# A change to a kernel

A Trainium2 kernel in Tile for eight cores. Each change is traced through the code before it is run; then its result is given, and at the end why.

## The inputs

From the reference program:

~~~python
kernel_name = 'mk_adaln_d1_jaxref_r8_f9d887'
~~~

The reference program's inputs, by name, type and shape, before any split over the cores:

~~~text
L0_attn_x: bfloat16 [4, 1024, 256]
L0_attn_Wq: bfloat16 [256, 256]
L0_attn_Wk: bfloat16 [256, 64]
L0_attn_Wv: bfloat16 [256, 64]
L0_attn_Wout: bfloat16 [256, 256]
L0_ffn_gate_w: bfloat16 [64, 256]
L0_ffn_gate_bias: bfloat16 [64]
L0_ffn_w1: bfloat16 [64, 64, 256]
L0_ffn_w2: bfloat16 [64, 256, 64]
L0_ffn_shared_up: bfloat16 [256, 256]
L0_ffn_shared_down: bfloat16 [256, 256]
L0_c: bfloat16 [4, 256]
L0_wmod: bfloat16 [256, 1536]
~~~

## The kernel

This version passes the check below.

~~~python
import numpy as np
from contextlib import ExitStack
import concourse.bass as bass
import concourse.tile as tile
from concourse import mybir
from ml_dtypes import bfloat16 as npbf16
BF = mybir.dt.bfloat16
F32 = mybir.dt.float32
ACT = mybir.ActivationFunctionType
ALU = mybir.AluOpType
def input_shard_spec():
    return {
        "L0_attn_x": (("core_a", "core_b"), None, None),
        "L0_c": (("core_a", "core_b"), None),
    }
def _consts():
    ident = np.eye(128, dtype=np.float32)
    rot = np.zeros((128, 128), np.float32)
    sel = np.zeros((128, 128), np.float32)
    e16 = np.zeros((128, 128), np.float32)
    for kh in range(4):
        o = 32 * kh
        for d in range(8):
            rot[o + d + 8, o + d] = -1.0
            rot[o + d, o + d + 8] = 1.0
        sel[o + 16, kh] = 1.0
        e16[0, o + 16] = 1.0
    frac = np.arange(0, 16, 2, dtype=np.float32) / np.float32(16)
    ts = np.float32(10000.0) ** frac
    ang = np.arange(1024, dtype=np.float32)[:, None] * (np.float32(1.0) / ts)[None, :]
    cs = np.zeros((128, 2, 1024), np.float32)
    for kh in range(4):
        for d in range(16):
            cs[32 * kh + d, 0] = np.cos(ang[:, d % 8])
            cs[32 * kh + d, 1] = np.sin(ang[:, d % 8])
        cs[32 * kh + 16, 0] = 1.0
    cs2 = np.stack([cs, np.concatenate([cs[:, :, 512:], cs[:, :, :512]], axis=2)], axis=0)
    aug = np.arange(128) % 32 == 16
    onesk = np.ones((128, 128), np.float32)
    onesk[aug, :] = 0.0
    onesk[:, aug] = 0.0
    pack = np.concatenate([ident, rot, sel, e16, onesk], axis=1).astype(npbf16)
    epsc = np.zeros((128, 7), np.float32)
    epsc[:, 0] = 1e-5
    epsc[:, 1] = 1e-6
    epsc[:, 2] = np.where(aug, 1.0, 1e-6)
    epsc[:, 3] = np.where((np.arange(128) // 32) % 2 == 0, 0.0, -30000.0)
    epsc[:, 4] = np.where((np.arange(128) // 32) % 2 == 1, 0.0, -30000.0)
    epsc[:, 5] = (np.arange(128) // 32) % 2 == 0
    epsc[:, 6] = (np.arange(128) // 32) % 2 == 1
    ex = np.zeros((64, 32, 2, 64), np.float32)
    for e in range(64):
        ex[e, e % 32, e // 32, :] = 1.0
    return ident, pack, cs2.reshape(2 * 128, 2048).astype(npbf16), epsc, ex.reshape(64, 4096).astype(npbf16)
def kernel(tc, ins, outs):
    nc = tc.nc
    P = 128
    x, c_in = ins["L0_attn_x"], ins["L0_c"]
    out = outs[0]
    ident_np, pack_np, cs_np, eps_np, ex_np = _consts()
    ident32_d = nc.inline_tensor(ident_np, name="ident32")
    pack_d = nc.inline_tensor(pack_np, name="packc")
    cs_d = nc.inline_tensor(cs_np, name="cossin")
    eps_d = nc.inline_tensor(eps_np, name="epsc")
    ex_d = nc.inline_tensor(ex_np, name="expand")
    E = mybir.EngineType
    nc.scalar.preload_act_table_set("natural_log_exp_and_others")
    pid = nc.sync.partition_id()
    half = pid % 2
    with ExitStack() as es:
        cp = es.enter_context(tc.tile_pool(name="const", bufs=1))
        wk = es.enter_context(tc.tile_pool(name="work", bufs=2))
        pp = es.enter_context(tc.tile_pool(name="probs", bufs=4))
        dr = es.enter_context(tc.tile_pool(name="dram", bufs=2, space=bass.MemoryType.DRAM))
        psS = es.enter_context(tc.psum_pool(name="psS", bufs=2))
        psA = es.enter_context(tc.psum_pool(name="psA", bufs=1))
        psH = es.enter_context(tc.psum_pool(name="psH", bufs=1))
        psY = es.enter_context(tc.psum_pool(name="psY", bufs=1))
        psM = es.enter_context(tc.psum_pool(name="psM", bufs=1))
        bank = {"a": psA, "h": psH, "y": psY, "m": psM}
        def ps(tag, shape, dt, name):
            return bank[tag].tile(shape, dt, name=name, tag=tag)
        es.enter_context(tc.manual_schedule(engines={E.PE, E.Activation, E.DVE, E.Pool, E.SP}))
        mm = nc.tensor.matmul
        cT = cp.tile([P, 2], BF, name="cT")
        with nc.allow_non_contiguous_dma(reason="tiny"):
            nc.scalar.dma_start(out=cT[:], in_=c_in[0, :].rearrange("(k p) -> p k", p=P))
        wmod = cp.tile([P, 2, 1536], BF, name="wmod")
        wmv = ins["L0_wmod"].rearrange("(k p) m -> p k m", p=P)
        nc.scalar.dma_start(out=wmod[:, :, 0:512], in_=wmv[:, :, 0:512])
        eps = cp.tile([P, 7], F32, name="eps")
        nc.scalar.dma_start(out=eps[:], in_=eps_d[:, :])
        xt = cp.tile([P, 8, 256], BF, name="xt")
        nc.sync.dma_start(out=xt[:, 0:4, :], in_=x[0, bass.ds(half * 512, 512), :].rearrange("(t p) c -> p t c", p=P))
        nc.sync.dma_start(out=xt[:, 4:8, :], in_=x[0, bass.ds((1 - half) * 512, 512), :].rearrange("(t p) c -> p t c", p=P))
        pack = cp.tile([P, 640], BF, name="pack")
        nc.sync.dma_start(out=pack[:], in_=pack_d[:, :])
        ident, rot, sel, e16, onesk = (pack[:, 128 * i : 128 * i + 128] for i in range(5))
        wkv = cp.tile([P, 2, 2, 64], BF, name="wkv")
        nc.sync.dma_start(out=wkv[:, :, 0, :], in_=ins["L0_attn_Wk"].rearrange("(k p) m -> p k m", p=P))
        wqn = cp.tile([P, 2, 256], BF, name="wqn")
        nc.sync.dma_start(out=wqn[:], in_=ins["L0_attn_Wq"].rearrange("(k p) m -> p k m", p=P))
        cs = cp.tile([P, 2, 1024], BF, name="cs")
        nc.sync.dma_start(out=cs[:].rearrange("p a b -> p (a b)"), in_=cs_d[bass.ds(half * 128, 128), :])
        nc.sync.dma_start(out=wkv[:, :, 1, :], in_=ins["L0_attn_Wv"].rearrange("(k p) m -> p k m", p=P))
        nc.sync.dma_start(out=wmod[:, :, 512:1536], in_=wmv[:, :, 512:1536])
        wo = cp.tile([P, 4, 256], BF, name="wo")
        wo_v = ins["L0_attn_Wout"].rearrange("(kh g d) c -> kh d g c", kh=4, g=4)
        ones = cp.tile([P, 512], BF, name="ones")
        nc.vector.memset(ones[:], 1.0)
        wt_ = psS.tile([P, 2, 512], F32, name="warmup", tag="s")
        def warm(n, w=None):
            for _ in range(n):
                mm(wt_[:, 0, :] if w is None else w, lhsT=ones[:, 0:128], rhs=ones[:], start=True, stop=True)
        wkp = cp.tile([P, 2, 2, 4, 32], BF, name="wkp")
        nc.vector.memset(wkp[:], 0.0)
        wq = cp.tile([P, 2, 2, 4, 4, 32], BF, name="wq")
        nc.vector.memset(wq[:], 0.0)
        nc.vector.memset(wo[:], 0.0)
        va = cp.tile([P, 8, 4, 32], BF, name="va")
        nc.gpsimd.memset(va[:], 1.0)
        for kh in range(4):
            nc.sync.dma_start(out=wo[32 * kh : 32 * kh + 16, :, :], in_=wo_v[kh])
        w2n = [wk.tile([P, 32, 128], BF, name=f"w2n{i}", tag="sqb") for i in range(2)]
        w2v = ins["L0_ffn_w2"].rearrange("e (p t) i -> p e (t i)", t=2)
        for q in range(4):
            nc.sync.dma_start(out=w2n[q // 2][:, 16 * (q % 2) : 16 * (q % 2) + 16, :], in_=w2v[:, 16 * q : 16 * q + 16, :])
        ident32 = cp.tile([P, 128], F32, name="ident32")
        nc.sync.dma_start(out=ident32[:], in_=ident32_d[:, :])
        bias = cp.tile([P, 64], BF, name="bias")
        nc.sync.dma_start(out=bias[:], in_=ins["L0_ffn_gate_bias"][:].partition_broadcast(P))
        w1T = cp.tile([P, 2, 34 * 128], BF, name="w1T")
        w2T = cp.tile([P, 34, 2, 128], BF, name="w2T")
        gwT = cp.tile([P, 2, 64], BF, name="gwT")
        sdT = cp.tile([P, 2, 256], BF, name="sdT")
        nc.sync.dma_start_transpose(out=gwT[:], in_=ins["L0_ffn_gate_w"][:, :])
        w1f = ins["L0_ffn_w1"].rearrange("e i h -> (e i) h")
        for q in range(4):
            nc.sync.dma_start_transpose(out=w1T[:, :, q * 1024 : (q + 1) * 1024], in_=w1f[q * 1024 : (q + 1) * 1024, :])
        nc.sync.dma_start_transpose(out=w1T[:, :, 4096:4352], in_=ins["L0_ffn_shared_up"][:, :])
        nc.sync.dma_start_transpose(out=sdT[:], in_=ins["L0_ffn_shared_down"][:, :])
        ex = cp.tile([64, 32, 128], BF, name="ex")
        nc.sync.dma_start(out=ex[:].rearrange("p a b -> p (a b)"), in_=ex_d[:, :])
        wkv_k = wkv[:, :, 0, :].rearrange("p k (h d) -> p k h d", h=4)
        nc.gpsimd.tensor_copy(wkp[:, :, 0, :, 0:16], wkv_k)
        nc.gpsimd.tensor_copy(wkp[:, :, 1, :, 8:16], wkv_k[:, :, :, 0:8])
        nc.gpsimd.tensor_scalar(wkp[:, :, 1, :, 0:8], wkv_k[:, :, :, 8:16], -1.0, None, op0=ALU.mult)
        sce = cp.tile([P, 2], F32, name="sce")
        nc.scalar.activation(sce[:], cT[:], ACT.Exp, scale=-1.0)
        wqv = [wqn[:, k, :].rearrange("p (h g d) -> p g h d", h=4, g=4) for k in range(2)]
        for k in range(2):
            nc.scalar.copy(wq[:, k, 0, :, :, 0:16], wqv[k])
            nc.gpsimd.tensor_copy(wq[:, k, 1, :, :, 8:16], wqv[k][:, :, :, 0:8])
            nc.gpsimd.tensor_scalar(wq[:, k, 1, :, :, 0:8], wqv[k][:, :, :, 8:16], -1.0, None, op0=ALU.mult)
        sc = cp.tile([P, 2], BF, name="sc")
        modc = cp.tile([P, 8], F32, name="modc")
        gg = cp.tile([P, 2, 256], F32, name="gg")
        wog = cp.tile([P, 4, 256], BF, name="wog")
        def modcols(lo, cols, tag):
            mps = ps(tag, [P, 4], F32, "mps")
            for j, cb_ in enumerate(cols):
                for k in range(2):
                    mm(mps[:, j : j + 1], lhsT=wmod[:, k, cb_ * 128 : cb_ * 128 + 128], rhs=sc[:, k : k + 1], start=(k == 0), stop=(k == 1))
            return lambda: (
                nc.vector.tensor_copy(modc[:, lo : lo + 2], mps[:, 0:2]),
                nc.vector.tensor_scalar(modc[:, lo + 2 : lo + 4], mps[:, 2:4], 1.0, None, op0=ALU.add),
            )
        st = cp.tile([P, 8, 6], F32, name="st")
        mv = cp.tile([P, 8, 2], F32, name="mv")
        rs = cp.tile([P, 8], F32, name="rs")
        xn = wk.tile([P, 8, 256], BF, name="xn", tag="w2r", bufs=3)
        hT = cp.tile([P, 2, 1024], BF, name="hT")
        kTh = [cp.tile([P, 1024], BF, name=f"kT{i}") for i in range(2)]
        def k_fin(i, t1, ri, lo):
            nc.vector.tensor_tensor(kTh[i][:, lo : lo + 512], t1[:, 0, :], ri[:], op=ALU.mult)
        qT = cp.tile([P, 4, 4, 128], BF, name="qT")
        def bn(t):
            nc.vector.bn_stats(st[:, t, :], xt[:, t, :])
        def ag(t):
            nc.vector.bn_aggr(mv[:, t, :], st[:, t, :])
        def rstd(hf):
            s_ = slice(hf * 4, hf * 4 + 4)
            nc.scalar.activation(rs[:, s_], mv[:, s_, 1], ACT.Ln, bias=eps[:, 0:1])
            nc.scalar.activation(rs[:, s_], rs[:, s_], ACT.Exp, scale=-0.5)
        def xnorm(u, eng):
            eng.tensor_scalar(xn[:, u, :], xt[:, u, :], mv[:, u, 0:1], rs[:, u : u + 1], op0=ALU.subtract, op1=ALU.mult)
        def transposes(hf, k, tag):
            tp = ps(tag, [P, 512], BF, "tp")
            for t in range(4):
                nc.tensor.transpose(tp[:, t * 128 : t * 128 + 128], xn[:, hf * 4 + t, k * 128 : k * 128 + 128], ident)
            return tp
        def hT_dve(hf, k, tp):
            nc.vector.tensor_scalar(hT[:, k, hf * 512 : hf * 512 + 512], tp[:], modc[:, 2 + k : 3 + k], modc[:, k : k + 1], op0=ALU.mult, op1=ALU.add)
        def hT_act(hf, k, tp):
            nc.scalar.activation(hT[:, k, hf * 512 : hf * 512 + 512], tp[:], ACT.Identity, scale=modc[:, 2 + k : 3 + k], bias=modc[:, k : k + 1])
        def kproj(hf, rt, dst):
            if rt == 0:
                mm(dst, lhsT=e16, rhs=ones[:], start=True, stop=False)
            for k in range(2):
                mm(dst, lhsT=wkp[:, k, rt, :, :].rearrange("p h d -> p (h d)"), rhs=hT[:, k, hf * 512 : hf * 512 + 512], start=(k == 0 and rt == 1), stop=(k == 1))
        def vproj(hf, tag):
            vp = ps(tag, [P, 4, 64], F32, "vp")
            for t in range(4):
                for k in range(2):
                    mm(vp[:, t, :], lhsT=hT[:, k, hf * 512 + t * 128 : hf * 512 + t * 128 + 128], rhs=wkv[:, k, 1, :], start=(k == 0), stop=(k == 1))
            return vp
        def v_evac(hf, vp):
            nc.vector.tensor_copy(va[:, hf * 4 : hf * 4 + 4, :, 0:16], vp[:].rearrange("p t (h d) -> p t h d", h=4))
        def rope_mults(nm, plain, rotd, n, w, tok0, pool_t2):
            t1 = wk.tile([P, n, w], BF, name="t1" + nm, tag="t1")
            t2 = wk.tile([P, n, w], BF, name="t2" + nm, tag="t2")
            csb = [cs[:, i, tok0 : tok0 + w].unsqueeze(1).broadcast_to([P, n, w]) for i in range(2)]
            (nc.gpsimd if pool_t2 else nc.vector).tensor_tensor(t2[:], rotd.rearrange("p (n w) -> p n w", n=n), csb[1], op=ALU.mult)
            nc.vector.tensor_tensor(t1[:], plain.rearrange("p (n w) -> p n w", n=n), csb[0], op=ALU.mult)
            return t1, t2
        def rope_sum(t1, t2, eng=None):
            (eng or nc.vector).tensor_tensor(t1[:], t1[:], t2[:], op=ALU.add)
        def sumsq(sq, n, tag, w):
            ss = ps(tag, [P, w], F32, "ss")
            for g in range(n):
                mm(ss[:], lhsT=onesk, rhs=sq[:, g * w : g * w + w], start=(g == 0), stop=(g == n - 1))
            return ss
        def rinv_ln(ss, w, dim):
            ri = wk.tile([P, w], F32, name="ri", tag=f"ri{w}")
            nc.scalar.activation(ri[:], ss[:], ACT.Ln, scale=1.0 / dim, bias=eps[:, 2:3])
            return ri
        def rinv_exp(ri, w, off=None):
            rib = wk.tile([P, w], BF, name="rib", tag=f"rib{w}")
            nc.scalar.activation(rib[:], ri[:], ACT.Exp, scale=-0.5, bias=0.0 if off is None else eps[:, 3 + off : 4 + off])
            return rib
        s_tiles, p_tiles, av_tiles = {}, {}, {}
        def S(n):
            if n >= 64:
                return
            c, kb, hp = n // 16, (n % 16) // 2, n % 2
            s = psS.tile([P, 2, 512], F32, name="s", tag="s")
            for h2 in range(2):
                o = 64 * h2
                mm(s[:, h2, :], lhsT=kTh[hp][o : o + 64, kb * 128 : kb * 128 + 128], rhs=qT[o : o + 64, c, :, :].rearrange("p g t -> p (g t)"), start=True, stop=True)
            s_tiles[n] = s
        def EXP(n):
            hp = n % 2
            if hp == 0:
                p_tiles[n // 2] = pp.tile([P, 4, 512], BF, name="pt", tag="pt")
            pt = p_tiles[n // 2]
            nc.scalar.activation(pt[:, 2 * hp : 2 * hp + 2, :], s_tiles.pop(n)[:], ACT.Exp, scale=0.25)
        def AV(kk):
            c, kb = kk // 8, kk % 8
            if kb == 0:
                av_tiles[c] = ps("a", [P, 512], F32, "av")
            av, pt = av_tiles[c], p_tiles.pop(kk)
            for kh in range(4):
                mm(av[32 * kh : 32 * kh + 32, :], lhsT=va[:, kb, kh, :], rhs=pt[:, 2 * (kh % 2) + kh // 2, :], start=(kb == 0), stop=(kb == 7), tile_position=(0, 32 * kh))
        x1s, x2bs, st_ = {}, {}, {}
        def c_avs(c):
            avs = wk.tile([P, 4, 128], BF, name="avs", tag="avs")
            nc.vector.tensor_copy(avs[:].rearrange("p g t -> p (g t)"), av_tiles.pop(c)[:])
            st_["avs"] = avs
        def c_dn(c):
            avs = st_["avs"]
            dn = ps("m", [P, 4, 4], F32, "dn")
            for g in range(4):
                mm(dn[:, g, :], lhsT=avs[:, g, :], rhs=sel[:, 0:4], start=True, stop=True)
            rec = wk.tile([P, 4, 4], F32, name="rec", tag="rec")
            nc.vector.reciprocal(rec[:], dn[:])
            recb = wk.tile([P, 4, 4, 32], BF, name="recb", tag="recb")
            nc.vector.tensor_copy(recb[:], rec[:].unsqueeze(3).broadcast_to([P, 4, 4, 32]))
            st_["recb"] = recb
        def c_db(c):
            avs, recb = st_["avs"], st_["recb"]
            db = ps("m", [P, 4, 128], F32, "db")
            for g in range(4):
                mm(db[:, g, :], lhsT=recb[:, g, :, :].rearrange("p a b -> p (a b)"), rhs=ident, start=True, stop=True)
            enc = wk.tile([P, 4, 128], BF, name="enc", tag="enc")
            nc.vector.tensor_tensor(enc[:], avs[:], db[:], op=ALU.mult)
            st_["enc"] = enc
        def c_ap(c):
            enc = st_["enc"]
            ap = ps("m", [P, 256], F32, "ap")
            for g in range(4):
                mm(ap[:], lhsT=enc[:, g, :], rhs=wog[:, g, :], start=(g == 0), stop=(g == 3))
            x1 = wk.tile([P, 256], F32, name="x1", tag="x1", bufs=3)
            nc.vector.tensor_tensor(x1[:], ap[:], xt[:, c, :], op=ALU.add)
            x1s[c] = x1
            st2 = wk.tile([P, 6], F32, name="st2", tag="st2")
            mv2 = wk.tile([P, 2], F32, name="mv2", tag="mv2")
            nc.vector.bn_stats(st2[:], x1[:])
            nc.vector.bn_aggr(mv2[:], st2[:])
            st_["mv2"] = mv2
        def c_rs(c):
            r2s = wk.tile([P, 1], F32, name="r2s", tag="r2s")
            nc.scalar.activation(r2s[:], st_["mv2"][:, 1:2], ACT.Ln, bias=eps[:, 0:1])
            nc.scalar.activation(r2s[:], r2s[:], ACT.Exp, scale=-0.5)
            st_["r2s"] = r2s
        def c_x2(c):
            x2 = wk.tile([P, 256], F32, name="x2", tag="x2", bufs=1)
            nc.vector.tensor_scalar(x2[:], x1s[c][:], st_["mv2"][:, 0:1], st_["r2s"][:], op0=ALU.subtract, op1=ALU.mult)
            st_["x2"] = x2
        def c_tp2(c):
            x2 = st_["x2"]
            tp = ps("m", [P, 2, 128], F32, "tp2")
            for k in range(2):
                nc.tensor.transpose(tp[:, k, :], x2[:, k * 128 : k * 128 + 128], ident32[:])
            x2f = wk.tile([P, 2, 128], F32, name="x2f", tag="x2f", bufs=1)
            x2b = wk.tile([P, 2, 128], BF, name="x2b", tag="x2b")
            for k in range(2):
                if c == 3 and k == 1:
                    nc.scalar.activation(x2f[:, k, :], tp[:, k, :], ACT.Identity, scale=modc[:, 6 + k : 7 + k], bias=modc[:, 4 + k : 5 + k])
                else:
                    nc.vector.tensor_scalar(x2f[:, k, :], tp[:, k, :], modc[:, 6 + k : 7 + k], modc[:, 4 + k : 5 + k], op0=ALU.mult, op1=ALU.add)
            nc.vector.tensor_copy(x2b[:], x2f[:])
            x2bs[c] = x2b
            st_["x2f"] = x2f
        gw32 = cp.tile([P, 2, 64], F32, name="gw32")
        def c_lg(c):
            x2f = st_["x2f"]
            lg = ps("m", [P, 64], F32, "lg")
            for k in range(2):
                mm(lg[:], lhsT=x2f[:, k, :], rhs=gw32[:, k, :], start=(k == 0), stop=(k == 1))
            st_["lg"] = lg
        def c_sg(c):
            scr = wk.tile([P, 64], F32, name="scr", tag="scr")
            nc.scalar.activation(scr[:], st_["lg"][:], ACT.Exp, scale=-1.0)
            st_["scr"] = scr
        def c_r1(c):
            scr = st_["scr"]
            nc.vector.tensor_scalar(scr[:], scr[:], 1.0, None, op0=ALU.add)
            nc.vector.reciprocal(scr[:], scr[:])
            sb = wk.tile([P, 64], F32, name="sb", tag="sb")
            nc.vector.tensor_tensor(sb[:], scr[:], bias[:], op=ALU.add)
            st_["sb"] = sb
        def c_r2(c):
            sb = st_["sb"]
            t8 = wk.tile([P, 8, 8], F32, name="t8", tag="t8")
            for g in range(8):
                nc.vector.max(t8[:, g, :], sb[:, g * 8 : g * 8 + 8])
            gs = wk.tile([P, 8], F32, name="gs", tag="gs")
            nc.vector.tensor_tensor(gs[:], t8[:, :, 0], t8[:, :, 1], op=ALU.add)
            gm = wk.tile([P, 8], F32, name="gm", tag="gm")
            nc.vector.max(gm[:], gs[:])
            msk = wk.tile([P, 8], F32, name="msk", tag="msk")
            nc.vector.tensor_scalar(msk[:], gs[:], gm[:, 3:4], -1e30, op0=ALU.is_lt, op1=ALU.mult)
            st_["msk"] = msk
        def c_r3(c):
            sb, msk, scr = st_["sb"], st_["msk"], st_["scr"]
            mk = wk.tile([P, 64], F32, name="mk", tag="mk")
            nc.vector.tensor_tensor(mk[:].rearrange("p (g e) -> p g e", g=8), sb[:].rearrange("p (g e) -> p g e", g=8), msk[:].unsqueeze(2).broadcast_to([P, 8, 8]), op=ALU.add)
            m8 = wk.tile([P, 8], F32, name="m8", tag="m8")
            nc.vector.max(m8[:], mk[:])
            wd = wk.tile([P, 2, 32], BF, name="wd", tag="wd")
            sm = wk.tile([P, 1], F32, name="sm", tag="sm", bufs=3)
            nc.vector.scalar_tensor_tensor(wd[:].rearrange("p t i -> p i t"), mk[:].rearrange("p (i t) -> p i t", t=2), m8[:, 5:6], scr[:].rearrange("p (i t) -> p i t", t=2), op0=ALU.is_ge, op1=ALU.mult, accum_out=sm[:])
            st_["wd"] = wd
            sms[c] = sm
        sms = {}
        def c_sm(c):
            sm = sms[c]
            nc.vector.tensor_scalar(sm[:], sm[:], 1e-20, 0.4, op0=ALU.add, op1=ALU.mult)
            nc.vector.reciprocal(sm[:], sm[:])
        wbs = {}
        def c_wt(c):
            wtp = ps("m", [64, 128], BF, "wtp")
            nc.tensor.transpose(wtp[:], st_["wd"][:].rearrange("p t i -> p (t i)"), ident)
            wts = wk.tile([64, 128], BF, name="wts", tag="wts")
            nc.vector.tensor_copy(wts[:], wtp[:])
            st_["wts"] = wts
            if c < 3:
                wdr = dr.tile([64, 128], BF, name="wdr", tag="wdr")
                nc.sync.dma_start(out=wdr[:], in_=wts[:])
                wb = wk.tile([P, 32, 128], BF, name="wb", tag="sqb")
                for q in range(2):
                    for t in range(2):
                        nc.sync.dma_start(
                            out=wb[64 * t : 64 * t + 64, 16 * q : 16 * q + 16, :].rearrange("p i k -> p (i k)"),
                            in_=wdr[32 * t + 16 * q : 32 * t + 16 * q + 16, :].rearrange("i k -> (i k)").partition_broadcast(64),
                        )
                wbs[c] = wb
        sqs, ys = {}, {}
        GR = [8, 0, 1, 2, 3, 4, 5, 6, 7]
        def mm1(c, h, j, blk):
            for k in range(2):
                mm(h[:, j, :], lhsT=w1T[:, k, blk * 128 : blk * 128 + 128], rhs=x2bs[c][:, k, :], start=(k == 0), stop=(k == 1))
        def e_up(c, i, act=False):
            b4 = GR[i]
            nb = 4 if b4 < 8 else 2
            h = ps("h" if i % 2 == 1 or (i == 8 and c < 2) else "m", [P, 4, 128], F32, "h")
            for j in range(nb):
                mm1(c, h, j, b4 * 4 + j)
            u = wk.tile([P, 4, 128], BF, name="u", tag="u", bufs=5)
            if act:
                nc.scalar.activation(u[:, 0:nb, :], h[:, 0:nb, :], ACT.Relu)
            else:
                nc.vector.tensor_scalar(u[:, 0:nb, :], h[:, 0:nb, :], 0.0, None, op0=ALU.max)
            sq = wk.tile([P, 4, 128], BF, name="sq", tag="sq", bufs=14)
            if act and i % 2 == 1:
                nc.scalar.activation(sq[:, 0:nb, :], u[:, 0:nb, :], ACT.Square)
            else:
                (nc.vector if i % 2 == 1 else nc.gpsimd).tensor_tensor(sq[:, 0:nb, :], u[:, 0:nb, :], u[:, 0:nb, :], op=ALU.mult)
            sqs[c, i] = sq
        def e_w(c, i, eng=None):
            b4 = GR[i]
            if b4 < 8:
                sq = sqs[c, i]
                (eng or nc.vector).tensor_tensor(sq[:], sq[:], wbs[c][:, b4 * 4 : b4 * 4 + 4, :], op=ALU.mult)
        def e_mm2(y, r2, j, blk, first, last):
            mm(y, lhsT=r2[:, j, :], rhs=w2T[:, blk, :, :].rearrange("p t h -> p (t h)"), start=first, stop=last)
        gg1 = gg[:, 1, :].rearrange("p (h t) -> p h t", t=2)
        def e_down(c, i):
            b4 = GR[i]
            if i == 0:
                ys[c] = ps("y", [P, 2, 256], F32, "y")
                for j in range(2):
                    e_mm2(ys[c][:, 1, :], sqs[c, i], j, b4 * 4 + j, j == 0, j == 1)
            else:
                for j in range(4):
                    e_mm2(ys[c][:, 0, :], sqs[c, i], j, b4 * 4 + j, i == 1 and j == 0, i == 8 and j == 3)
        def e_base(c):
            t = wk.tile([P, 256], F32, name="yb", tag="yb")
            nc.vector.tensor_tensor(t[:].rearrange("p (h t) -> p h t", t=2), ys[c][:, 1, :].rearrange("p (t h) -> p h t", t=2), gg1, op=ALU.mult)
            (nc.vector if c == 3 else nc.gpsimd).tensor_tensor(t[:], t[:], x1s[c][:], op=ALU.add)
            ys[c, "b"] = t
        oall = cp.tile([P, 4, 256], BF, name="oall")
        every = [cp.tile([P, 8, 256], BF, name=f"every{c}") for c in range(4)]
        hold = {}
        def open_cc():
            hold["cc"] = es.enter_context(tc.collective(replica_groups=[list(range(8))], shared_outs=[e[:] for e in every], sems=4))
        def e_out(c):
            cc = hold["cc"]
            yo = wk.tile([P, 256], F32, name="yo", tag="yo", bufs=1)
            nc.vector.scalar_tensor_tensor(yo[:].rearrange("p (h t) -> p h t", t=2), ys[c][:, 0, :].rearrange("p (t h) -> p h t", t=2), sms[c][:], gg1, op0=ALU.mult, op1=ALU.mult)
            nc.vector.tensor_tensor(oall[:, c, :], yo[:], ys[c, "b"][:], op=ALU.add)
            hold[c] = cc.remote_dma_broadcast_einops(every[c][:], oall[:, c, :], remote_sem=cc.sems[c], repeat="R p f -> S p R f")
        def e_store(c):
            cc = hold["cc"]
            cc.wait_inc(cc.sems[c], hold[c], acquire=[every[c][:]])
            for b in range(2):
                (nc.sync if b == 0 or c < 3 else nc.scalar).dma_start(
                    out=out[2 * b : 2 * b + 2].rearrange("b (r t p) c -> t p (b r) c", p=P, r=2)[c],
                    in_=every[c][:, 4 * b : 4 * b + 4, :],
                )
        w2e = [w[:].rearrange("p (b e) (t i) -> p b t e i", e=2, t=2) for w in w2n]
        def w2_arrange(b4):
            w2r = wk.tile([P, 8, 2, 2, 64], BF, name="w2r", tag="w2r", bufs=3)
            o = 8 * b4 % 16
            for t in range(2):
                nc.gpsimd.tensor_copy(w2r[:, :, t, :, :], w2e[b4 // 2][:, o : o + 8, t, :, :])
            st_["w2r", b4] = w2r
        def w2_step(b4, tag):
            tp = ps(tag, [P, 4, 2, 128], BF, "tpw")
            for bb in range(4):
                for t in range(2):
                    mm(tp[:, bb, t, :], lhsT=st_["w2r", b4 // 2][:, (b4 % 2) * 4 + bb, t, :, :].rearrange("p e i -> p (e i)"), rhs=ident, start=True, stop=True, is_transpose=True)
            nc.vector.tensor_copy(w2T[:, b4 * 4 : b4 * 4 + 4, :, :], tp[:])
        def q_proj(c):
            qp = ps("h", [P, 4, 128], F32, "qp")
            for g in range(4):
                for k in range(2):
                    mm(qp[:, g, :], lhsT=wq[:, k, 0, g, :, :].rearrange("p h d -> p (h d)"), rhs=hT[:, k, c * 128 : c * 128 + 128], start=(k == 0), stop=(k == 1))
            raw = wk.tile([P, 512], BF, name="raw", tag="raw")
            nc.vector.tensor_copy(raw[:], qp[:].rearrange("p g t -> p (g t)"))
            sq = wk.tile([P, 512], BF, name="sqq", tag="sqq")
            nc.vector.tensor_tensor(sq[:], raw[:], raw[:], op=ALU.mult)
            st_["q"] = raw, sq
        def q_ss(c):
            st_["qss"] = sumsq(st_["q"][1], 4, "h", 128)
        def q_ri(c):
            st_["qri"] = rinv_exp(rinv_ln(st_["qss"], 128, 256), 128)
        def q_cs(c):
            raw = st_["q"][0][:].rearrange("p (g t) -> p g t", g=4)
            csr = wk.tile([P, 2, 128], BF, name="csr", tag="csr")
            nc.vector.tensor_tensor(csr[:], cs[:, :, c * 128 : c * 128 + 128], st_["qri"][:].unsqueeze(1).broadcast_to([P, 2, 128]), op=ALU.mult)
            a = wk.tile([P, 4, 128], BF, name="qa", tag="t1")
            b = wk.tile([P, 4, 128], BF, name="qb", tag="t2")
            nc.vector.tensor_tensor(b[:], raw, csr[:, 1:2, :].broadcast_to([P, 4, 128]), op=ALU.mult)
            nc.vector.tensor_tensor(a[:], raw, csr[:, 0:1, :].broadcast_to([P, 4, 128]), op=ALU.mult)
            st_["qab"] = a, b
        def q_rot(c):
            a, b = st_["qab"]
            r = ps("h", [P, 512], F32, "rq")
            mm(r[:], lhsT=rot, rhs=b[:].rearrange("p g t -> p (g t)"), start=True, stop=True)
            nc.vector.tensor_tensor(qT[:, c, :, :].rearrange("p g t -> p (g t)"), a[:].rearrange("p g t -> p (g t)"), r[:], op=ALU.add)
        for t in range(4):
            bn(t)
        nc.vector.tensor_scalar(sce[:], sce[:], 1.0, None, op0=ALU.add)
        for t in range(4):
            ag(t)
        nc.vector.reciprocal(sce[:], sce[:])
        nc.vector.tensor_tensor(sc[:], sce[:], cT[:], op=ALU.mult)
        rstd(0)
        warm(13)
        mod0 = modcols(0, [0, 1, 2, 3], "a")
        warm(4)
        bn(4)
        mod0()
        for u in range(4):
            xnorm(u, nc.vector)
        tp0 = transposes(0, 0, "h")
        tp1 = transposes(0, 1, "m")
        bn(5)
        hT_dve(0, 0, tp0)
        hT_act(0, 1, tp1)
        for t in (6, 7):
            bn(t)
        for t in range(4, 8):
            ag(t)
        rstd(1)
        warm(4)
        kp0 = psS.tile([P, 2, 512], F32, name="kp0", tag="s")
        kproj(0, 0, kp0[:, 0, :])
        sqk = wk.tile([P, 512], BF, name="sqk", tag="sqq")
        nc.scalar.activation(sqk[:], kp0[:, 0, :], ACT.Square)
        kr0 = ps("y", [P, 512], F32, "kr0")
        kproj(0, 1, kr0[:])
        qp0 = psS.tile([P, 2, 512], F32, name="qp0", tag="s")
        qr0 = ps("a", [P, 512], F32, "qr0")
        def qproj0(rt, dst):
            for g in range(4):
                for k in range(2):
                    mm(dst[:, g * 128 : g * 128 + 128], lhsT=wq[:, k, rt, g, :, :].rearrange("p h d -> p (h d)"), rhs=hT[:, k, 0:128], start=(k == 0), stop=(k == 1))
        qproj0(0, qp0[:, 0, :])
        ssk = sumsq(sqk, 1, "h", 512)
        sqq = wk.tile([P, 512], BF, name="sqq0", tag="sqq")
        nc.scalar.activation(sqq[:], qp0[:, 0, :], ACT.Square)
        k1, k2 = rope_mults("k", kp0[:, 0, :], kr0[:], 1, 512, 0, False)
        lnk = rinv_ln(ssk, 512, 64)
        qproj0(1, qr0[:])
        ssq = sumsq(sqq, 4, "m", 128)
        rope_sum(k1, k2, nc.gpsimd)
        rika = rinv_exp(lnk, 512, 0)
        lnq = rinv_ln(ssq, 128, 256)
        riq = rinv_exp(lnq, 128)
        rikb = rinv_exp(lnk, 512, 1)
        q1, q2 = rope_mults("q", qp0[:, 0, :], qr0[:], 4, 128, 0, False)
        rope_sum(q1, q2)
        k_fin(0, k1, rika, 0)
        nc.vector.tensor_tensor(qT[:, 0, :, :], q1[:], riq[:].unsqueeze(1).broadcast_to([P, 4, 128]), op=ALU.mult)
        k_fin(1, k1, rikb, 0)
        for u in range(4, 8):
            xnorm(u, nc.vector)
        vp0 = vproj(0, "h")
        w2_ = ps("m", [P, 512], F32, "warm2")
        warm(5, w2_[:])
        S(0)
        S(1)
        tp2 = transposes(1, 0, "m")
        tp3 = transposes(1, 1, "y")
        v_evac(0, vp0)
        hT_dve(1, 0, tp2)
        hT_dve(1, 1, tp3)
        fill = {}
        post = {}
        def at(n, *fs):
            fill.setdefault(n, []).extend(fs)
        def late(n, *fs):
            post.setdefault(n, []).extend(fs)
        K1 = {}
        def k1_plain():
            K1["p"] = ps("h", [P, 512], F32, "kp1")
            kproj(1, 0, K1["p"][:])
            K1["sq"] = wk.tile([P, 512], BF, name="sqk1", tag="sqq")
        def k1_rot():
            K1["r"] = ps("m", [P, 512], F32, "kr1")
            kproj(1, 1, K1["r"][:])
        def k1_sq():
            nc.scalar.activation(K1["sq"][:], K1["p"][:], ACT.Square)
        def k1_mult():
            K1["t"] = rope_mults("k1", K1["p"][:], K1["r"][:], 1, 512, 512, False)
            rope_sum(*K1["t"], nc.gpsimd)
        def k1_ss():
            K1["ss"] = sumsq(K1["sq"], 1, "y", 512)
        def k1_ri():
            ln = rinv_ln(K1["ss"], 512, 64)
            K1["ri"] = rinv_exp(ln, 512)
        def k1_fin():
            t = K1["t"][0][:, 0, :]
            nc.vector.tensor_tensor(t, t, K1["ri"][:], op=ALU.mult)
            for i in range(2):
                nc.vector.tensor_scalar(kTh[i][:, 512:1024], t, eps[:, 5 + i : 6 + i], None, op0=ALU.mult)
        def v1():
            v_evac(1, vproj(1, "h"))
        at(0, k1_plain)
        at(1, k1_sq, k1_rot, k1_ss, k1_mult)
        at(2, k1_ri)
        at(3, k1_fin, v1)
        G = {}
        def mod1():
            modcols(4, [6, 7, 8, 9], "h")()
            scb = cp.tile([P, 2, 128], BF, name="scb")
            nc.vector.tensor_copy(scb[:], sc[:].unsqueeze(2).broadcast_to([P, 2, 128]))
            G["scb"] = scb
        def mod2():
            gps = ps("h", [P, 512], F32, "gps")
            for j, base in enumerate((512, 1280)):
                for k in range(2):
                    mm(gps[:, j * 256 : j * 256 + 256], lhsT=G["scb"][:, k, :], rhs=wmod[:, k, base : base + 256], start=(k == 0), stop=(k == 1))
            G["gps"] = gps
            gsg = wk.tile([P, 512], F32, name="gsg", tag="ri512")
            nc.vector.tensor_scalar(gsg[:], gps[:], 0.0, 2.0, op0=ALU.is_ge, op1=ALU.mult)
            nc.vector.tensor_scalar(gsg[:], gsg[:], -1.0, None, op0=ALU.add)
            G["gsg"] = gsg
        def mod3():
            gab = gg[:].rearrange("p a b -> p (a b)")
            nc.vector.tensor_tensor(gab, G["gps"][:], G["gsg"][:], op=ALU.mult)
            nc.vector.scalar_tensor_tensor(gab, gab, 0.25, G["gsg"][:], op0=ALU.max, op1=ALU.mult)
        def mod4():
            nc.gpsimd.tensor_tensor(wog[:], wo[:], gg[:, 0:1, :].broadcast_to([P, 4, 256]), op=ALU.mult)
        W = lambda j: (lambda: w2_step(j, "ym"[j % 2]))
        A = lambda j: (lambda: w2_arrange(j))
        at(2, A(0))
        at(4, mod1, A(1))
        at(5, W(0))
        at(6, mod2)
        at(7, W(1), A(2))
        at(8, mod3)
        at(9, W(2))
        late(9, lambda: q_proj(1))
        at(10, mod4, A(3))
        at(11, W(3))
        late(11, lambda: q_ss(1))
        at(13, W(4), lambda: q_ri(1), lambda: q_cs(1))
        late(13, lambda: q_rot(1))
        at(15, W(5))
        at(16, lambda: w2_step(6, "y"))
        at(18, lambda: w2_step(7, "y"))
        at(18, lambda: nc.gpsimd.tensor_copy(gw32[:], gwT[:]))
        at(20, lambda: nc.gpsimd.tensor_copy(w2T[:, 32:34, :, :], sdT[:].rearrange("p b (h t) -> p b t h", t=2)))
        at(21, open_cc)
        for c in range(3):
            B = 16 * (c + 1)
            F = lambda f, c=c: (lambda: f(c))
            late(B - 1, F(c_avs))
            late(B + 0, F(c_dn))
            late(B + 1, F(c_db))
            late(B + 2, F(c_ap))
            at(B + 4, F(c_rs), F(c_x2))
            late(B + 5, F(c_tp2))
            late(B + 6, F(c_lg))
            at(B + 7, F(c_sg))
            at(B + 8, F(c_r1))
            at(B + 9, F(c_r2))
            at(B + 10, F(c_r3))
            late(B + 11, F(c_wt))
            at(B + 13, F(c_sm))
            if c < 2:
                Q = lambda f, c=c: (lambda: f(c + 2))
                late(B + 3, Q(q_proj))
                late(B + 5, Q(q_ss))
                at(B + 7, Q(q_ri), Q(q_cs))
                late(B + 7, Q(q_rot))
            for i in range(9 if c < 2 else 4):
                at(B + 8 + ((5 * i) // 4 if c < 2 else 2 * i), lambda c=c, i=i: e_up(c, i))
            if c < 2:
                for i in range(9):
                    at(B + 18 + (5 * i) // 4, lambda c=c, i=i: e_w(c, i))
                    at(B + 19 + (5 * i) // 4, lambda c=c, i=i: e_down(c, i))
                at(B + 21, F(e_base))
                at(B + 30, F(e_out))
        at(55, lambda: e_store(0))
        for n in range(64):
            EXP(n)
            for f in fill.get(n, []):
                f()
            S(n + 2)
            if n % 4 == 3:
                AV((n - 3) // 2)
                AV((n - 1) // 2)
            for f in post.get(n, []):
                f()
        us = []
        pair = {}
        def wexp(wts, b4, dst):
            for j in range(4):
                mm(dst[:, j, :], lhsT=ex[:, b4 * 4 + j, :], rhs=wts[:], start=True, stop=True)
            return dst
        def up(b8):
            nb = 8 if b8 < 4 else 2
            h = psS.tile([P, 8, 128], F32, name="hs", tag="s")
            for j in range(nb):
                mm1(3, h, j, b8 * 8 + j)
            if len(us) % 2 == 0:
                pair["t"] = wk.tile([P, 2, 8, 128], BF, name="ut", tag="w2r", bufs=3)
            u = pair["t"][:, len(us) % 2, 0:nb, :]
            nc.scalar.activation(u, h[:, 0:nb, :], ACT.Relu)
            us.append(u)
        c_avs(3)
        wa_ = ps("a", [P, 512], F32, "warm3")
        e_up(2, 4, True)
        e_up(2, 5, True)
        c_dn(3)
        e_up(2, 6, True)
        e_up(2, 7, True)
        c_db(3)
        e_up(2, 8, True)
        e_down(2, 0)
        e_w(2, 1)
        e_w(2, 2, nc.gpsimd)
        e_w(2, 3)
        c_ap(3)
        e_w(2, 4)
        e_down(2, 1)
        e_down(2, 2)
        e_down(2, 3)
        c_rs(3)
        e_w(2, 5)
        e_w(2, 6, nc.gpsimd)
        e_down(2, 4)
        c_x2(3)
        e_w(2, 7)
        e_down(2, 5)
        c_tp2(3)
        e_w(2, 8)
        e_down(2, 6)
        warm(2, wa_[:])
        c_lg(3)
        c_sg(3)
        e_store(1)
        up(4)
        nc.gpsimd.tensor_tensor(us[0], us[0], us[0], op=ALU.mult)
        c_r1(3)
        up(0)
        nc.gpsimd.tensor_tensor(us[1], us[1], us[1], op=ALU.mult)
        up(1)
        nc.gpsimd.tensor_tensor(us[2], us[2], us[2], op=ALU.mult)
        e_down(2, 7)
        c_r2(3)
        up(2)
        e_down(2, 8)
        nc.scalar.activation(us[3], us[3], ACT.Square)
        up(3)
        e_base(2)
        c_r3(3)
        c_wt(3)
        wts3 = st_["wts"]
        e_out(2)
        e_store(2)
        pend = {}
        def wnew(b4):
            pend[b4] = wexp(wts3, b4, ps("hma"[b4 % 3], [P, 4, 128], F32, "wbp"))
        def wmul(b4):
            wbp = pend.pop(b4)
            r2 = us[1 + b4 // 2][:, (b4 % 2) * 4 : (b4 % 2) * 4 + 4, :]
            if b4 % 2 == 1:
                wsb = wk.tile([P, 4, 128], BF, name="wsb", tag="wsb")
                nc.scalar.copy(wsb[:], wbp[:])
                wbp = wsb
            nc.vector.tensor_tensor(r2, r2, wbp[:], op=ALU.mult)
        def down(b4):
            r2 = us[1 + b4 // 2][:, (b4 % 2) * 4 : (b4 % 2) * 4 + 4, :]
            for j in range(4):
                e_mm2(yt[:, 0, :], r2, j, b4 * 4 + j, b4 == 0 and j == 0, b4 == 7 and j == 3)
        yt = ps("y", [P, 2, 256], F32, "y")
        ys[3] = yt
        wnew(0)
        wnew(1)
        for j in range(2):
            e_mm2(yt[:, 1, :], us[0], j, 32 + j, j == 0, j == 1)
        nc.scalar.activation(us[4][:, 0:4, :], us[4][:, 0:4, :], ACT.Square)
        wmul(0)
        nc.vector.tensor_tensor(us[4][:, 4:8, :], us[4][:, 4:8, :], us[4][:, 4:8, :], op=ALU.mult)
        wnew(2)
        wmul(1)
        c_sm(3)
        for b4 in range(8):
            if b4 + 3 < 8:
                wnew(b4 + 3)
            down(b4)
            if b4 + 2 < 8:
                wmul(b4 + 2)
            if b4 == 1:
                e_base(3)
        e_out(3)
        e_store(3)
~~~

## The check

Each version is built for the chip and then run in the instruction-level simulator with its race detector on. The run must end, and the outputs must be finite and agree with the reference within bounds. A version can fail by a data race, a semaphore race, a deadlock, NaN or inf, wrong values, a read of memory that it has not written, or a refusal by the build. The simulator fills memory that was never written with NaN and refuses most reads of bytes that still belong to an earlier tile. Tile gives a tile its slot at its first write; tiles of one tag take their slots in the order in which the code first writes them, while other ready work may be reordered; a deadlock over slots is found when the kernel is built.

## Change 1, to the kernel above

~~~diff
--- before.py
+++ after.py
@@ -121,24 +121,24 @@
         nc.gpsimd.memset(va[:], 1.0)
         for kh in range(4):
             nc.sync.dma_start(out=wo[32 * kh : 32 * kh + 16, :, :], in_=wo_v[kh])
-        w2n = [wk.tile([P, 32, 128], BF, name=f"w2n{i}", tag="sqb") for i in range(2)]
-        w2v = ins["L0_ffn_w2"].rearrange("e (p t) i -> p e (t i)", t=2)
+        w2d = [dr.tile([256, 1024], BF, name=f"w2d{q}", tag=f"w2d{q}", bufs=1) for q in range(4)]
         for q in range(4):
-            nc.sync.dma_start(out=w2n[q // 2][:, 16 * (q % 2) : 16 * (q % 2) + 16, :], in_=w2v[:, 16 * q : 16 * q + 16, :])
+            nc.sync.dma_start(out=w2d[q][:, :].rearrange("h (e i) -> h e i", e=16), in_=ins["L0_ffn_w2"][16 * q : 16 * q + 16].rearrange("e h i -> h e i"))
         ident32 = cp.tile([P, 128], F32, name="ident32")
         nc.sync.dma_start(out=ident32[:], in_=ident32_d[:, :])
         bias = cp.tile([P, 64], BF, name="bias")
         nc.sync.dma_start(out=bias[:], in_=ins["L0_ffn_gate_bias"][:].partition_broadcast(P))
         w1T = cp.tile([P, 2, 34 * 128], BF, name="w1T")
-        w2T = cp.tile([P, 34, 2, 128], BF, name="w2T")
+        w2T = cp.tile([P, 34, 256], BF, name="w2T")
         gwT = cp.tile([P, 2, 64], BF, name="gwT")
-        sdT = cp.tile([P, 2, 256], BF, name="sdT")
         nc.sync.dma_start_transpose(out=gwT[:], in_=ins["L0_ffn_gate_w"][:, :])
         w1f = ins["L0_ffn_w1"].rearrange("e i h -> (e i) h")
         for q in range(4):
             nc.sync.dma_start_transpose(out=w1T[:, :, q * 1024 : (q + 1) * 1024], in_=w1f[q * 1024 : (q + 1) * 1024, :])
         nc.sync.dma_start_transpose(out=w1T[:, :, 4096:4352], in_=ins["L0_ffn_shared_up"][:, :])
-        nc.sync.dma_start_transpose(out=sdT[:], in_=ins["L0_ffn_shared_down"][:, :])
+        nc.sync.dma_start_transpose(out=w2T[:, 32:34, :], in_=ins["L0_ffn_shared_down"][:, :])
+        for q in range(4):
+            nc.sync.dma_start_transpose(out=w2T[:, 8 * q : 8 * q + 8, :], in_=w2d[q][:, :])
         ex = cp.tile([64, 32, 128], BF, name="ex")
         nc.sync.dma_start(out=ex[:].rearrange("p a b -> p (a b)"), in_=ex_d[:, :])
         wkv_k = wkv[:, :, 0, :].rearrange("p k (h d) -> p k h d", h=4)
@@ -403,8 +403,8 @@
                 sq = sqs[c, i]
                 (eng or nc.vector).tensor_tensor(sq[:], sq[:], wbs[c][:, b4 * 4 : b4 * 4 + 4, :], op=ALU.mult)
         def e_mm2(y, r2, j, blk, first, last):
-            mm(y, lhsT=r2[:, j, :], rhs=w2T[:, blk, :, :].rearrange("p t h -> p (t h)"), start=first, stop=last)
-        gg1 = gg[:, 1, :].rearrange("p (h t) -> p h t", t=2)
+            mm(y, lhsT=r2[:, j, :], rhs=w2T[:, blk, :], start=first, stop=last)
+        gg1 = gg[:, 1, :]
         def e_down(c, i):
             b4 = GR[i]
             if i == 0:
@@ -416,7 +416,7 @@
                     e_mm2(ys[c][:, 0, :], sqs[c, i], j, b4 * 4 + j, i == 1 and j == 0, i == 8 and j == 3)
         def e_base(c):
             t = wk.tile([P, 256], F32, name="yb", tag="yb")
-            nc.vector.tensor_tensor(t[:].rearrange("p (h t) -> p h t", t=2), ys[c][:, 1, :].rearrange("p (t h) -> p h t", t=2), gg1, op=ALU.mult)
+            nc.vector.tensor_tensor(t[:], ys[c][:, 1, :], gg1, op=ALU.mult)
             (nc.vector if c == 3 else nc.gpsimd).tensor_tensor(t[:], t[:], x1s[c][:], op=ALU.add)
             ys[c, "b"] = t
         oall = cp.tile([P, 4, 256], BF, name="oall")
@@ -427,7 +427,7 @@
         def e_out(c):
             cc = hold["cc"]
             yo = wk.tile([P, 256], F32, name="yo", tag="yo", bufs=1)
-            nc.vector.scalar_tensor_tensor(yo[:].rearrange("p (h t) -> p h t", t=2), ys[c][:, 0, :].rearrange("p (t h) -> p h t", t=2), sms[c][:], gg1, op0=ALU.mult, op1=ALU.mult)
+            nc.vector.scalar_tensor_tensor(yo[:], ys[c][:, 0, :], sms[c][:], gg1, op0=ALU.mult, op1=ALU.mult)
             nc.vector.tensor_tensor(oall[:, c, :], yo[:], ys[c, "b"][:], op=ALU.add)
             hold[c] = cc.remote_dma_broadcast_einops(every[c][:], oall[:, c, :], remote_sem=cc.sems[c], repeat="R p f -> S p R f")
         def e_store(c):
@@ -438,19 +438,6 @@
                     out=out[2 * b : 2 * b + 2].rearrange("b (r t p) c -> t p (b r) c", p=P, r=2)[c],
                     in_=every[c][:, 4 * b : 4 * b + 4, :],
                 )
-        w2e = [w[:].rearrange("p (b e) (t i) -> p b t e i", e=2, t=2) for w in w2n]
-        def w2_arrange(b4):
-            w2r = wk.tile([P, 8, 2, 2, 64], BF, name="w2r", tag="w2r", bufs=3)
-            o = 8 * b4 % 16
-            for t in range(2):
-                nc.gpsimd.tensor_copy(w2r[:, :, t, :, :], w2e[b4 // 2][:, o : o + 8, t, :, :])
-            st_["w2r", b4] = w2r
-        def w2_step(b4, tag):
-            tp = ps(tag, [P, 4, 2, 128], BF, "tpw")
-            for bb in range(4):
-                for t in range(2):
-                    mm(tp[:, bb, t, :], lhsT=st_["w2r", b4 // 2][:, (b4 % 2) * 4 + bb, t, :, :].rearrange("p e i -> p (e i)"), rhs=ident, start=True, stop=True, is_transpose=True)
-            nc.vector.tensor_copy(w2T[:, b4 * 4 : b4 * 4 + 4, :, :], tp[:])
         def q_proj(c):
             qp = ps("h", [P, 4, 128], F32, "qp")
             for g in range(4):
@@ -604,26 +591,15 @@
             nc.vector.scalar_tensor_tensor(gab, gab, 0.25, G["gsg"][:], op0=ALU.max, op1=ALU.mult)
         def mod4():
             nc.gpsimd.tensor_tensor(wog[:], wo[:], gg[:, 0:1, :].broadcast_to([P, 4, 256]), op=ALU.mult)
-        W = lambda j: (lambda: w2_step(j, "ym"[j % 2]))
-        A = lambda j: (lambda: w2_arrange(j))
-        at(2, A(0))
-        at(4, mod1, A(1))
-        at(5, W(0))
+        at(4, mod1)
         at(6, mod2)
-        at(7, W(1), A(2))
         at(8, mod3)
-        at(9, W(2))
-        late(9, lambda: q_proj(1))
-        at(10, mod4, A(3))
-        at(11, W(3))
-        late(11, lambda: q_ss(1))
-        at(13, W(4), lambda: q_ri(1), lambda: q_cs(1))
-        late(13, lambda: q_rot(1))
-        at(15, W(5))
-        at(16, lambda: w2_step(6, "y"))
-        at(18, lambda: w2_step(7, "y"))
+        late(7, lambda: q_proj(1))
+        at(10, mod4)
+        late(9, lambda: q_ss(1))
+        at(11, lambda: q_ri(1), lambda: q_cs(1))
+        late(12, lambda: q_rot(1))
         at(18, lambda: nc.gpsimd.tensor_copy(gw32[:], gwT[:]))
-        at(20, lambda: nc.gpsimd.tensor_copy(w2T[:, 32:34, :, :], sdT[:].rearrange("p b (h t) -> p b t h", t=2)))
         at(21, open_cc)
         for c in range(3):
             B = 16 * (c + 1)
@@ -646,7 +622,7 @@
                 late(B + 3, Q(q_proj))
                 late(B + 5, Q(q_ss))
                 at(B + 7, Q(q_ri), Q(q_cs))
-                late(B + 7, Q(q_rot))
+                late(B + 8, Q(q_rot))
             for i in range(9 if c < 2 else 4):
                 at(B + 8 + ((5 * i) // 4 if c < 2 else 2 * i), lambda c=c, i=i: e_up(c, i))
             if c < 2:
~~~

### Trace

1. The diff, in order.
   - Load: `w2n` (SBUF, tag `sqb`) goes. Four DRAM tiles `w2d{q}` of [256, 1024], bufs=1, are filled by SP DMAs.
   - `w2T` becomes [P, 34, 256]. `sdT` goes; `w2T[:, 32:34, :]` and `w2T[:, 8q:8q+8, :]` are filled by DMA transposes.
   - `e_mm2`, `gg1`, `e_base` and `e_out` use a plain h order instead of the (t h) order.
   - `w2e`, `w2_arrange` and `w2_step` go (Pool copies, PE transposes, DVE copies; PSUM tags `y`, `m`; tag `w2r`).
   - Schedule: the A/W entries go. `q_proj(1)` moves from late 9 to late 7, `q_ss(1)` from 11 to 9, `q_ri`/`q_cs` from at 13 to at 11, `q_rot` from late 13 to late 12 (PSUM tag `h`). The `sdT` copy at 20 goes.
   - `q_rot(c+2)` moves from late B+7 to late B+8 (tag `h`).

2. Is each `w2d` filled correctly? The source `ins["L0_ffn_w2"][16q:16q+16]` is viewed as h e i, [256, 16, 64]; the destination is w2d viewed as "h (e i) -> h e i", [256, 16, 64]. So w2d[q][h, 64e'+i] = w2[16q+e', h, i]. Runs are 64 bf16 = 128 B with a contiguous last dim. There are 256·16 = 4096 runs, 256 per engine over 16 engines, far below the 65,535 descriptor limit that the Trainium skill's DMA page gives. The shapes agree.

3. Does the transpose put the right element in place? The unchanged load `w1T[:, :, q*1024:...]` from [1024, 256] fixes the convention out[p, b, r] = in[r, 128b+p]. For `w2T[:, 8q:8q+8, :]` from [256, 1024], out[p, b, h] = w2d[q][h, 128b+p]. Block 8q+b then holds experts 16q+2b and 16q+2b+1, with i = p % 64. For q=0, b=0 these are experts 0 and 1; for q=3, b=7 they are 62 and 63. The rows of `w1f` for block blk are 128·blk+p, the same (e i) pair. Shared blocks 32 and 33 take `shared_down` directly, as `sdT[p, b, h]` did. All 34 blocks are covered. Dtype is 2-byte, the destination is SBUF, and the partition count is a multiple of 16, as the DMA page of the Trainium skill requires.

4. Is a transpose able to read `w2d` early? The writer and reader name the same DRAM tile `w2d[q]`, so Tile records a read after write and emits the wait; `wdr` relies on the same tracking. The transposes are all issued on SP, one stream, so two streams cannot be in flight together. SP waiting here holds up only `ex` and later DMAs; the awaited DMAs need no compute result. This closes.

5. Do consumers agree on the h order? Old output column t·128+p meant h = 2p+t, undone by "(t h) -> h t". Now column h of `w2T` is h itself, and `e_base`, `e_out` and `gg1` are plain [P, 256]. The operands `t[:]`, `ys[c][:, 1, :]` and `gg1` all have shape [128, 256]; one tensor input is in PSUM, which is legal for VectorE. `e_mm2` streams 256 fp32 columns, 1 KiB, inside one bank.

6. Slot tags after the removals. `sqb` now holds `wb` for c=0, 1, 2 over two slots; c=2 waits for the `e_w(0, ·)` readers, already written earlier in the code. `w2r` now holds `xn` and three `ut` pairs over three slots; the third reuses `xn`, whose last reader is `transposes(1, 1)`. SBUF falls by `sdT`; no space question arises.

7. The `h` bank, bufs=1, with the loop order EXP(n), fill[n], S(n+2), AV, post[n]. Uses in code order:
   - n=0: `kp1`, read by `k1_sq` and `k1_mult` at 1.
   - n=3: `vp`, read inside `v1`.
   - n=4: `mps`, read inside `mod1`.
   - n=6: `gps`, written in `mod2` and read there by the `gsg` instruction.
   - n=7, post: `qp` in `q_proj(1)`, first write `mm(qp[:, g, :], ...)`.
   - n=8: `mod3` runs `nc.vector.tensor_tensor(gab, G["gps"][:], G["gsg"][:], op=ALU.mult)`, a second read of `gps`.
   So `qp` asks for the single slot at 7 while `gps` still has a reader at 8. Before the change `q_proj(1)` stood at late 9, after that reader.

8. Can `mod3` run before `qp` is needed? `gps` is released only after all its accessors, the `mod3` multiply included. The first matmul of `qp` on PE needs that release. On DVE the next instructions at 7 are `nc.vector.tensor_copy(raw[:], qp[:]...)` and the `sqq` multiply, and they precede `mod3` in the code. `tc.manual_schedule(engines={E.PE, E.Activation, E.DVE, E.Pool, E.SP})` names DVE and PE, so their written order is taken as the issue order, and VectorE's queue is strict FIFO by the Trainium skill's PSUM page. The cycle: PE `qp` matmul waits for release of `gps`; the release waits for DVE `mod3`; `mod3` stands behind the DVE copy into `raw`; the copy waits for the PE matmul. Nothing on another engine breaks it. Only if the scheduler moved `mod3` ahead of the copy would it open, which the manual order argues against.

9. Remaining `h` uses. `ss` at late 9, read at 11; `rq` at late 12, read there by the DVE add. For c+2: `qp` at late B+3, `ss` at late B+5, read at B+7, `rq` at late B+8; `e_up(c, 1)` takes `h` at B+9, after it. `e_up(c-1, 8)` takes `h` at B+2, before `qp`. These hold.

10. The data path through `w2d` and the transposes holds on the printed lines. The early `q_proj(1)` forms a closed wait over the one `h` slot between PE and DVE, independent of timing, and it would be found while scheduling, before any value is computed. The forecast is a deadlock; the residual doubt is whether the written order on DVE is binding.

Verdict before the run: it deadlocks (chance of passing: 9 in 100).

### Result

The version deadlocked.

~~~text
concourse.bass_interp.DeadlockException: Deadlock detected!
Tile qp_491 (needed by I-492, InstMatmult from kernel.py::445) is waiting for a slot of tag 'h' of pool 'psH' (bufs=1); all of that tag's slots are held by gps_468.
If the tiles on a line above must be live at the same time, raise bufs= for their tag or give some of them another tag.
Core 0, ins I-493, InstMatmult from kernel.py::445 deadlocked waiting for instruction I-492, InstMatmult from kernel.py::445 to start in instruction I-493
Core 0, ins I-494, InstMatmult from kernel.py::445 deadlocked waiting for instruction I-493, InstMatmult from kernel.py::445 to start in instruction I-494
Core 0, ins I-498, InstMatmult from kernel.py::445 deadlocked waiting for instruction I-497, InstMatmult from kernels/tile_own_f
~~~

## Trying a fix

Steps 7 and 8 found this fault: `qp_491`, needed by I-492, is `q_proj(1)` at late 7, and `gps_468` holds the one slot of tag `h` until `mod3` at 8. The message is cut. A repair must write `qp` after `mod3`; late 8 does.

~~~diff
--- before.py
+++ after.py
@@ -595,5 +595,5 @@
         at(6, mod2)
         at(8, mod3)
-        late(7, lambda: q_proj(1))
+        late(8, lambda: q_proj(1))
         at(10, mod4)
         late(9, lambda: q_ss(1))
~~~

At late 8 the code has already written both reads of `gps`, so the `qp` matmul waits only for earlier work. `qp` is read inside `q_proj(1)`, before `ss` takes the slot at late 9; `rq` at late 12 follows the read of `ss` at 11, and S(16) comes at 14. No space is added. The remaining risk is a fault in the DRAM staging or its transposes that the deadlock hid, though steps 2 to 5 hold. Chance of passing: 88 in 100.

The patched version passed the check.

The pass confirms that writing `q_proj(1)` after `mod3` removes the deadlock, and that the staging through `w2d` meets the check; the patched version was not run on a chip. The patch cures the fault. It gives up one of the two callbacks by which `q_proj(1)` was moved earlier; the rest of the change stays. The try said that a repair must write `qp` after `mod3`; that is too strict, since the message also offers more slots or another tag. From the code, `y` and `m` have no new tile between `kr1` and `ss` at 1 and `dn` at late 16, so `qp` of `q_proj(1)` could take one of them. Writing `mod3` ahead of `q_proj(1)` at 7 is another place to mend. No run tested either.

## Why change 1 failed

The deciding rule is that a slot stays with its tile until the tile's last accessor is done; it decides here because `psH` has `bufs=1`, and the message names `gps_468` as the holder. In the kernel before the change `late(9, ...)` put `q_proj(1)` after `mod3`, so the last read of `gps` was written before the first write of `qp`. The VectorE half of the cycle is not printed in the message; it follows from the code's order and `manual_schedule`.

On a chip. The build stops while the instructions are being ordered, so no program exists and nothing reaches a chip.

The trace in hindsight. The forecast was right. Step 7 decided it by listing the uses of `h` in order, and step 8 closed the cycle through VectorE. The message confirms the tile, the tag and the holder. The doubt left in step 10, whether the written order on DVE binds, is settled for this case: nothing moved `mod3` ahead. The patched version passed, which bears out steps 2 to 5 on the staging and the h order as far as the check goes.

To carry over. When a change moves a producer earlier in a hand-ordered schedule, list every use of its tag and find the tile whose slot it takes, which for a tag of one slot is the previous tile. Every accessor of that tile, even one in a later callback, must be able to finish without waiting for the new tile. Writing them all before the new tile's first write secures this as far as the slot goes; one written later is safe only if nothing that it waits for, the order on its own engine included, leads back to the new tile.
